# A change to a kernel

A Trainium2 kernel in Tile for eight cores. Each change is traced through the code before it is run; then its result is given, and at the end why.

## The inputs

From the reference program:

~~~python
kernel_name = 'mk_vit_tower_d1_tok_img1024_r4_9b05f6'
~~~

The reference program's inputs, by name, type and shape, before any split over the cores:

~~~text
x: bfloat16 [32, 3, 96, 96]
L0_tok_W: bfloat16 [256, 768]
L0_tok_b: bfloat16 [256]
L0_tok_cls_token: bfloat16 [1, 1, 256]
L0_tok_pos_embedding: bfloat16 [1, 37, 256]
L0_attn_Wq: bfloat16 [256, 256]
L0_attn_bq: bfloat16 [256]
L0_attn_Wk: bfloat16 [256, 256]
L0_attn_bk: bfloat16 [256]
L0_attn_Wv: bfloat16 [256, 256]
L0_attn_bv: bfloat16 [256]
L0_attn_Wo: bfloat16 [256, 256]
L0_attn_bo: bfloat16 [256]
L0_attn_gamma: bfloat16 [256]
L0_attn_beta: bfloat16 [256]
L0_ffn_switch_w: bfloat16 [256, 8]
L0_ffn_switch_b: bfloat16 [8]
L0_ffn_w1: bfloat16 [8, 256, 1024]
L0_ffn_b1: bfloat16 [8, 1024]
L0_ffn_w2: bfloat16 [8, 1024, 256]
L0_ffn_b2: bfloat16 [8, 256]
~~~

## The kernel

This version passes the check below.

~~~python
import contextlib
import numpy as np
from concourse import mybir
import concourse.bass as bass
BF = mybir.dt.bfloat16
F16 = mybir.dt.float16
F32 = mybir.dt.float32
AL = mybir.AluOpType
AF = mybir.ActivationFunctionType
AX = mybir.AxisListType
NEG = -1e30
CAP = 64
def input_shard_spec():
    return {"x": (("core_a", "core_b", "hbm"), None, None, None)}
def _consts():
    import ml_dtypes
    cols = {}
    parts = []
    off = 0
    def add(name, a):
        nonlocal off
        full = np.zeros((128, a.shape[1]), np.float32)
        full[: a.shape[0]] = a
        cols[name] = (off, a.shape[0], a.shape[1])
        parts.append(full)
        off += a.shape[1]
    p = np.arange(128)
    sel = np.zeros((39, 128))
    for c in range(128):
        t = c % 64
        if t < 37:
            sel[t, c] = 1
            sel[37, c] = 1 if t > 0 else 0
            sel[38, c] = 1 if t == 0 else 0
    add("sel", sel)
    t = np.arange(37)
    add("mask", np.where(t[None, :] > t[:, None], NEG, 0.0))
    add("maskT", np.where(t[:, None] > t[None, :], NEG, 0.0))
    add("negI", np.where((p[:, None] % 64) == t[None, :], -1.0, 0.0))
    add("blk", ((p[:, None] // 64) == (p[None, :] // 64)) * ((p[:, None] % 64) < 37) * 1.0)
    add("hmask", ((p[:, None] // 16) == np.arange(8)[None, :]) * 1.0)
    add("iota8", np.tile(np.arange(8)[None, :], (128, 1)))
    add("valid", ((p[:, None] % 64) < 37) * 1.0)
    add("tri", (p[:, None] < p[None, :]) * 1.0)
    add("off8", np.tile(np.arange(8)[None, :] * float(CAP), (128, 1)))
    s = np.arange(2 * CAP)
    ei = np.concatenate([(np.arange(8)[:, None] == (2 * k + s[None, :] // CAP)) * 1.0 for k in range(4)], 1)
    add("eind", ei)
    return np.concatenate(parts, 1).astype(ml_dtypes.bfloat16), cols
def kernel(tc, ins, outs):
    nc = tc.nc
    out = outs[0]
    x = ins["x"]
    carr, cidx = _consts()
    cdram = nc.inline_tensor(carr, name="kconsts")
    NS = 8 * CAP
    with contextlib.ExitStack() as st:
        sb = st.enter_context(tc.sbuf_pool(name="sb", bufs=1))
        ps = st.enter_context(tc.psum_pool(name="ps", bufs=7))
        fps = st.enter_context(tc.psum_pool(name="fps", bufs=1))
        def pst(shape, dt=F32):
            n = int(np.prod(shape[1:]))
            t = ps.tile([128, 2048 // (4 if dt == F32 else 2)], dt, name="bank", tag="bank")
            v = t[:, 0:n]
            if len(shape) == 3:
                v = v.rearrange("p (a b) -> p a b", b=shape[2])
            elif len(shape) == 4:
                v = v.rearrange("p (a b c) -> p a b c", b=shape[2], c=shape[3])
            return v
        xa = sb.tile([72, 1536], BF, name="xa")
        nc.sync.dma_start(out=xa[:], in_=x.rearrange("b c (hp ph) w -> (b c hp) (ph w)", ph=16))
        wsb = sb.tile([128, 2, 768], BF, name="wsb")
        for a in range(2):
            nc.scalar.dma_start(out=wsb[:, a, :], in_=ins["L0_tok_W"][a * 128: a * 128 + 128, :])
        nc.scalar.preload_act_table_set("natural_log_exp_and_others")
        cst = sb.tile([128, carr.shape[1]], BF, name="cst")
        nc.sync.dma_start(out=cst[:], in_=cdram[:, :])
        def C(name):
            o, r, w = cidx[name]
            return cst[0:r, o: o + w]
        identt = sb.tile([128, 128], BF, name="identt")
        nc.gpsimd.memset(identt[:], 1.0)
        nc.gpsimd.affine_select(out=identt[:], in_=identt[:], compare_op=AL.is_equal, fill=0.0,
                                base=0, pattern=[[-1, 128]], channel_multiplier=1)
        ident = identt[:]
        pos = sb.tile([39, 256], BF, name="pos")
        nc.gpsimd.dma_start(out=pos[0:37, :], in_=ins["L0_tok_pos_embedding"][0])
        nc.gpsimd.dma_start(out=pos[37:38, :], in_=ins["L0_tok_b"][:].unsqueeze(0))
        nc.gpsimd.dma_start(out=pos[38:39, :], in_=ins["L0_tok_cls_token"][0])
        wk = sb.tile([128, 2, 256], BF, name="wk")
        wq = sb.tile([128, 2, 256], BF, name="wq")
        wv = sb.tile([128, 2, 256], BF, name="wv")
        wo = sb.tile([128, 2, 256], BF, name="wo")
        for t, n in ((wk, "Wk"), (wq, "Wq"), (wv, "Wv"), (wo, "Wo")):
            nc.sync.dma_start(out=t[:], in_=ins["L0_attn_" + n].rearrange("(a p) k -> p a k", p=128))
        bnat = sb.tile([68, 128], BF, name="bnat")
        nc.gpsimd.dma_start(out=bnat[0:2, :], in_=ins["L0_attn_bq"].rearrange("(a p) -> a p", p=128))
        nc.gpsimd.dma_start(out=bnat[2:4, :], in_=ins["L0_attn_bk"].rearrange("(a p) -> a p", p=128))
        swt = sb.tile([128, 2, 8], BF, name="swt")
        nc.scalar.dma_start(out=swt[:], in_=ins["L0_ffn_switch_w"].rearrange("(a p) k -> p a k", p=128))
        rows = sb.tile([1, 4, 256], BF, name="rows")
        for i, (n, eng) in enumerate((("bv", nc.gpsimd), ("gamma", nc.sync), ("beta", nc.sync), ("bo", nc.gpsimd))):
            eng.dma_start(out=rows[:, i, :], in_=ins["L0_attn_" + n][:].unsqueeze(0))
        nc.sync.dma_start(out=bnat[4:68, :], in_=ins["L0_ffn_b1"].rearrange("e (a p) -> (e a) p", p=128))
        b2 = sb.tile([8, 256], BF, name="b2")
        nc.sync.dma_start(out=b2[:], in_=ins["L0_ffn_b2"][:, :])
        swb = sb.tile([1, 8], BF, name="swb")
        last_small = nc.gpsimd.dma_start(out=swb[:], in_=ins["L0_ffn_switch_b"][:].unsqueeze(0))
        w1 = []
        w2 = []
        nw = 0
        for e in range(8):
            a = sb.tile([128, 2, 1024], BF, name=f"w1_{e}")
            b = sb.tile([128, 8, 256], BF, name=f"w2_{e}")
            for t, s in ((a, ins["L0_ffn_w1"][e].rearrange("(a p) f -> p a f", p=128)),
                         (b, ins["L0_ffn_w2"][e].rearrange("(a p) d -> p a d", p=128))):
                d = nc.sync.dma_start(out=t[:], in_=s)
                nw += 1
                if nw == 1:
                    tc.add_manual_dep(d.ins, last_small.ins.name, mybir.DependencyInfo(
                        mybir.DependencyClass.Sync, mybir.DependencyReason.DATA), reason="bulk weights after the small loads")
            w1.append(a)
            w2.append(b)
        epst = sb.tile([128, 1], F32, name="epst")
        nc.vector.memset(epst[:], 1e-5)
        ones = sb.tile([128, 128], BF, name="ones")
        nc.vector.memset(ones[:], 1.0)
        xT = sb.tile([128, 6, 4, 64], BF, name="xT")
        nc.vector.memset(xT[:].rearrange("p a b c -> p (a b c)").bitcast(mybir.dt.uint32), 0)
        va = sb.tile([128, 2, 16, 17], BF, name="va")
        nc.gpsimd.memset(va[:], 1.0)
        pT = [[sb.tile([128, 296 + 32], BF, name=f"pT{g}{c}") for c in range(2)] for g in range(2)]
        for g in range(2):
            for c in range(2):
                nc.gpsimd.memset(pT[g][c][:, 296:], 1.0)
        qT = sb.tile([128, 2, 4, 64], BF, name="qT")
        nc.gpsimd.memset(qT[:], 0.0)
        iot = sb.tile([128, NS], F16, name="iot")
        ioti = sb.tile([128, NS], mybir.dt.int32, name="ioti")
        nc.gpsimd.iota(ioti[:], pattern=[[1, NS]], base=1, channel_multiplier=0)
        nc.gpsimd.tensor_copy(iot[:], ioti[:])
        validf = sb.tile([128, 1], F32, name="validf")
        nc.gpsimd.tensor_copy(validf[:], C("valid"))
        hmx = sb.tile([128, 8, 74], BF, name="hmx")
        nc.gpsimd.tensor_copy(hmx[:], C("hmask").unsqueeze(2).to_broadcast((128, 8, 74)))
        nIx = sb.tile([128, 37, 8], BF, name="nIx")
        nc.gpsimd.tensor_copy(nIx[:], C("negI").unsqueeze(2).to_broadcast((128, 37, 8)))
        zt = sb.tile([128, 512], BF, name="zt")
        nc.vector.memset(zt[:].bitcast(mybir.dt.uint32), 0)
        fbank = fps.tile([128, 512], F32, name="fbank")
        def fill(n, w=512):
            for _ in range(n):
                nc.tensor.matmul(fbank[:, 0:w], zt[:, 0:128], zt[:, 0:w], start=True, stop=True)
        DVE = mybir.EngineType.DVE
        st.enter_context(tc.manual_schedule(engines={
            mybir.EngineType.PE, mybir.EngineType.DVE, mybir.EngineType.Activation}))
        fill(7)
        xav = xa[:].rearrange("p (h ph wp pw) -> p h ph wp pw", h=2, ph=8, wp=6)
        xap = sb.tile([72, 2, 6, 8, 16], BF, name="xap")
        for h in range(2):
            nc.vector.tensor_copy(xap[:, h], xav[:, h].rearrange("p ph wp pw -> p wp ph pw"))
        xps = []
        for h in range(2):
            p = pst([128, 3, 4, 36])
            pv = p.rearrange("p c b (hp wp) -> p b c hp wp", wp=6)
            for wp in range(6):
                nc.tensor.matmul(pv[:, :, :, :, wp], xap[:, h, wp].rearrange("p a b -> p (a b)"), ident[0:72, 0:72], start=True, stop=True)
            xps.append(p)
        xTv = xT[:].rearrange("p (c h) b t -> p h c b t", h=2)
        nc.scalar.copy(xTv[:, 0, :, :, 1:37], xps[0])
        nc.vector.tensor_copy(xTv[:, 1, :, :, 1:37], xps[1])
        wT = sb.tile([128, 2, 6, 128], BF, name="wT")
        for ec in range(2):
            p = pst([128, 6, 128], BF)
            for k in range(6):
                nc.tensor.transpose(p[:, k, :], wsb[:, ec, k * 128: k * 128 + 128], ident)
            if ec == 0:
                nc.scalar.copy(wT[:, ec], p)
            else:
                nc.vector.tensor_copy(wT[:, ec], p)
        def rstd(mv, name):
            ln = sb.tile([128, 1], F32, name=name + "ln")
            nc.scalar.activation(ln[:], mv[:, 1:2], AF.Ln, bias=epst[:, 0:1])
            rs = sb.tile([128, 1], F32, name=name + "rs")
            nc.scalar.activation(rs[:], ln[:], AF.Exp, scale=-0.5)
            return rs
        def stats(src, name):
            s6 = sb.tile([128, 6], F32, name=name + "s6")
            nc.vector.bn_stats(s6[:], src)
            mv = sb.tile([128, 2], F32, name=name + "mv")
            nc.vector.bn_aggr(mv[:], s6[:])
            return mv, rstd(mv, name)
        hb = sb.tile([128, 2, 256], F32, name="hb")
        hs = [sb.tile([128, 256], F32, name=f"hs{g}") for g in range(2)]
        xnT = sb.tile([128, 2, 256], BF, name="xnT")
        h2 = sb.tile([128, 2, 256], F32, name="h2")
        xn2T = sb.tile([128, 2, 256], BF, name="xn2T")
        xn2 = sb.tile([128, 2, 256], BF, name="xn2")
        onehot = sb.tile([128, 2, 8], BF, name="onehot")
        prob = sb.tile([128, 2], F32, name="prob")
        kb = sb.tile([128, 2, 8, 148], BF, name="kb")
        kT = sb.tile([128, 2, 148], BF, name="kT")
        gb = sb.tile([128, 512], F32, name="gb")
        bcol = sb.tile([128, 68], F32, name="bcol")
        bq4 = sb.tile([128, 2], F32, name="bq4")
        G = [dict(), dict()]
        def embed(g):
            p = pst([128, 256])
            nc.tensor.matmul(p, C("sel"), pos[:], start=True, stop=False)
            for i, k in enumerate((0, 2, 4, 1, 3, 5)):
                nc.tensor.matmul(p, xT[:, k, 2 * g: 2 * g + 2, :].rearrange("p a b -> p (a b)"),
                                 wT[:, :, k, :], start=False, stop=(i == 5))
            G[g]["h"] = p
        def apply1(g):
            mv, rs = G[g]["st"]
            xn = sb.tile([128, 256], BF, name=f"xn{g}")
            nc.vector.tensor_scalar(xn[:], G[g]["h"], mv[:, 0:1], rs[:, 0:1], AL.subtract, AL.mult)
            G[g]["xn"] = xn
        def xt(g, src, dst):
            q = pst([128, 2, 128], BF)
            for c in range(2):
                nc.tensor.transpose(q[:, c, :], src[:, c * 128: c * 128 + 128], ident)
            nc.scalar.copy(dst, q)
        def cmp(k, g):
            return xnT[:, k, g * 128: g * 128 + 128].rearrange("p (i t) -> p i t", t=64)[:, :, 0:37]
        def proj(g, c):
            p = pst([128, 2, 74])
            for i, w in ((0, wk), (1, wq)):
                for k in range(2):
                    nc.tensor.matmul(p[:, i, :], w[:, k, c * 128: c * 128 + 128], cmp(k, g), start=(k == 0), stop=(k == 1))
            G[g]["p", c] = p
        def kqev(g, c):
            p = G[g]["p", c]
            kk = kT[:, c, g * 74: g * 74 + 74]
            nc.vector.tensor_scalar(kk, p[:, 0, :], bcol[:, 2 + c: 3 + c], None, AL.add)
            nc.scalar.activation(qT[:, c, 2 * g: 2 * g + 2, 0:37], p[:, 1, :].rearrange("p (i t) -> p i t", t=37),
                                 AF.Identity, bias=bq4[:, c: c + 1], scale=0.25)
            nc.vector.tensor_tensor(kb[:, c, :, g * 74: g * 74 + 74], kk.unsqueeze(1).to_broadcast((128, 8, 74)), hmx[:], AL.mult)
        def vproj(g):
            p = pst([128, 256])
            for k in range(2):
                nc.tensor.matmul(p, xnT[:, k, g * 128: g * 128 + 128], wv[:, k, :], start=(k == 0), stop=False)
            nc.tensor.matmul(p, ones[0:1, :], rows[:, 0, :], start=False, stop=True)
            nc.scalar.copy(va[:, g, :, 0:16], p.rearrange("p (h d) -> p h d", d=16))
        def scores(g, c):
            S = pst([128, 8, 37])
            nc.tensor.matmul(S, C("sel")[0:37, :], C("mask").unsqueeze(1).to_broadcast((37, 8, 37)), start=True, stop=False)
            for j in range(2):
                i = (2 * g + j) * 37
                nc.tensor.matmul(S[64 * j: 64 * j + 64], qT[:, c, 2 * g + j, :], kb[:, c, :, i: i + 37], start=False, stop=True)
            G[g]["S", c] = S
        def scoresT(g, c):
            T = pst([128, 8, 37])
            nc.tensor.matmul(T, C("sel")[0:37, :], C("maskT").unsqueeze(1).to_broadcast((37, 8, 37)), start=True, stop=False)
            for h in range(8):
                for j in range(2):
                    i = (2 * g + j) * 37
                    nc.tensor.matmul(T[64 * j: 64 * j + 37, h, :], kb[:, c, h, i: i + 37], qT[:, c, 2 * g + j, 0:37], start=False, stop=False)
            G[g]["T", c] = T
        def smax(g, c):
            m = sb.tile([128, 8], BF, name=f"m{g}{c}")
            nc.vector.tensor_reduce(m[:], G[g]["S", c], AX.X, AL.max)
            D = sb.tile([128, 37, 8], BF, name=f"D{g}{c}")
            nc.vector.tensor_tensor(D[:], m[:].unsqueeze(1).to_broadcast((128, 37, 8)), nIx[:], AL.mult)
            G[g]["D", c] = D
        def sexp(g, c):
            T = G[g]["T", c]
            nc.tensor.matmul(T, C("blk"), G[g]["D", c][:].rearrange("p t h -> p h t"), start=False, stop=True)
            nc.scalar.activation(pT[g][c][:, 0:296], T.rearrange("p a b -> p (a b)"), AF.Exp)
        def pv(g, c):
            if c == 0:
                G[g]["O"] = pst([128, 16, 17])
            O = G[g]["O"]
            for h in range(8):
                hh = c * 8 + h
                for j in range(2):
                    nc.tensor.matmul(O[64 * j: 64 * j + 64, hh, :], pT[g][c][64 * j: 64 * j + 37, h * 37: h * 37 + 64],
                                     va[64 * j: 64 * j + 37, g, hh, :], start=True, stop=True)
        def onorm(g):
            O = G[g]["O"]
            ri = sb.tile([128, 16], F32, name=f"ri{g}")
            nc.vector.reciprocal(ri[:], O[:, :, 16])
            on = sb.tile([128, 16, 16], BF, name=f"on{g}")
            nc.vector.tensor_tensor(on[:], O[:, :, 0:16], ri[:].unsqueeze(2).to_broadcast((128, 16, 16)), AL.mult)
            G[g]["on"] = on
        def oproj(g):
            oT = sb.tile([128, 2, 128], BF, name=f"oT{g}")
            xt(g, G[g]["on"][:].rearrange("p a b -> p (a b)"), oT[:])
            G[g]["oT"] = oT
        def wproj(g):
            y = pst([128, 256])
            nc.tensor.matmul(y, ones[0:1, :], rows[:, 3, :], start=True, stop=False)
            for c in range(2):
                nc.tensor.matmul(y, G[g]["oT"][:, c, :], wo[:, c, :], start=False, stop=(c == 1))
            G[g]["y"] = y
        def t1(g):
            mv, rs = G[g]["st2"]
            t = sb.tile([128, 256], F32, name=f"t1{g}")
            nc.vector.scalar_tensor_tensor(t[:], G[g]["y"], mv[:, 0:1], gb[:, 0:256], AL.subtract, AL.mult)
            G[g]["t1"] = t
        def resid(g):
            mv, rs = G[g]["st2"]
            nc.vector.scalar_tensor_tensor(h2[:, g, :], G[g]["t1"][:], rs[:, 0:1], hb[:, g, :], AL.mult, AL.add)
        def apply3(g):
            mv, rs = G[g]["st3"]
            nc.vector.tensor_scalar(xn2[:, g, :], h2[:, g, :], mv[:, 0:1], rs[:, 0:1], AL.subtract, AL.mult)
        def logits(g):
            L = pst([128, 8])
            nc.tensor.matmul(L, ones[0:1, :], swb[:], start=True, stop=False)
            for c in range(2):
                nc.tensor.matmul(L, xn2T[:, c, g * 128: g * 128 + 128], swt[:, c, :], start=False, stop=(c == 1))
            G[g]["L"] = L
        def route(g):
            L = G[g]["L"]
            m8 = sb.tile([128, 8], F32, name=f"m8{g}")
            nc.vector.max(m8[:], L)
            mi = sb.tile([128, 8], mybir.dt.uint32, name=f"mi{g}")
            nc.vector.max_index(mi[:], m8[:], L)
            mif = sb.tile([128, 1], F32, name=f"mif{g}")
            nc.vector.tensor_copy(mif[:], mi[:, 0:1])
            nc.vector.tensor_scalar(onehot[:, g, :], C("iota8"), mif[:, 0:1], validf[:, 0:1], AL.is_equal, AL.mult)
            G[g]["m8"] = m8
        def rprob(g):
            nm = sb.tile([128, 1], F32, name=f"nm{g}")
            nc.vector.tensor_scalar(nm[:], G[g]["m8"][:, 0:1], -1.0, None, AL.mult)
            ex = sb.tile([128, 8], F32, name=f"ex{g}")
            se = sb.tile([128, 1], F32, name=f"se{g}")
            nc.scalar.activation(ex[:], G[g]["L"], AF.Exp, bias=nm[:, 0:1], accum_out=se[:, 0:1])
            G[g]["se"] = se
        embed(0)
        embed(1)
        G[0]["st"] = stats(G[0]["h"], "l10")
        G[1]["st"] = stats(G[1]["h"], "l11")
        p = pst([128, 68], BF)
        nc.tensor.transpose(p, bnat[:, :], ident[0:68, 0:68])
        fill(2)
        apply1(0)
        xt(0, G[0]["xn"], xnT[:, :, 0:128])
        nc.vector.tensor_copy(bcol[:], p)
        nc.vector.tensor_scalar(bq4[:], bcol[:, 0:2], 0.25, None, AL.mult)
        apply1(1)
        proj(0, 0)
        proj(0, 1)
        kqev(0, 0)
        kqev(0, 1)
        xt(1, G[1]["xn"], xnT[:, :, 128:256])
        vproj(0)
        proj(1, 0)
        proj(1, 1)
        scores(0, 0)
        scores(0, 1)
        smax(0, 0)
        scoresT(0, 0)
        smax(0, 1)
        scoresT(0, 1)
        kqev(1, 0)
        sexp(0, 0)
        vproj(1)
        kqev(1, 1)
        sexp(0, 1)
        scores(1, 0)
        pv(0, 0)
        scores(1, 1)
        scoresT(1, 0)
        smax(1, 0)
        pv(0, 1)
        scoresT(1, 1)
        onorm(0)
        sexp(1, 0)
        smax(1, 1)
        oproj(0)
        sexp(1, 1)
        pv(1, 0)
        wproj(0)
        pv(1, 1)
        p = pst([128, 512])
        nc.tensor.matmul(p, ones[0:1, :], rows[:, 1:3, :].rearrange("p a b -> p (a b)"), start=True, stop=True)
        for g in range(2):
            nc.scalar.copy(hs[g][:], G[g]["h"])
        nc.scalar.copy(gb[:], p)
        for g in range(2):
            nc.gpsimd.tensor_tensor(hb[:, g, :], hs[g][:], gb[:, 256:512], AL.add)
        G[0]["st2"] = stats(G[0]["y"], "l20")
        onorm(1)
        oproj(1)
        t1(0)
        wproj(1)
        resid(0)
        G[0]["st3"] = stats(h2[:, 0, :], "l30")
        G[1]["st2"] = stats(G[1]["y"], "l21")
        t1(1)
        apply3(0)
        resid(1)
        xt(0, xn2[:, 0, :], xn2T[:, :, 0:128])
        G[1]["st3"] = stats(h2[:, 1, :], "l31")
        logits(0)
        route(0)
        apply3(1)
        rprob(0)
        xt(1, xn2[:, 1, :], xn2T[:, :, 128:256])
        logits(1)
        route(1)
        rprob(1)
        nc.scalar.preload_act_table_set("gelu_apprx_tanh_and_others")
        R = pst([128, 2, 8])
        nc.tensor.matmul(R[:, 0, :], C("tri"), onehot[:, 0, :], start=True, stop=True)
        nc.tensor.matmul(R[:, 1, :], ones[:], onehot[:, 0, :], start=True, stop=False)
        nc.tensor.matmul(R[:, 1, :], C("tri"), onehot[:, 1, :], start=False, stop=True)
        uu = sb.tile([128, 2, 8], F32, name="uu")
        nc.vector.scalar_tensor_tensor(uu[:], R, float(CAP), onehot[:], AL.is_lt, AL.mult)
        rr = sb.tile([128, 2, 8], F32, name="rr")
        nc.vector.scalar_tensor_tensor(rr[:], R, 1.0, C("off8").unsqueeze(1).to_broadcast((128, 2, 8)), AL.add, AL.add)
        slot = sb.tile([128, 2], F32, name="slot")
        tmp = sb.tile([128, 2, 8], F32, name="tmp")
        nc.vector.tensor_tensor(tmp[:], rr[:], uu[:], AL.mult)
        nc.vector.tensor_reduce(slot[:], tmp[:], AX.X, AL.add)
        Sel = sb.tile([128, 2, NS], BF, name="Sel")
        xsT = sb.tile([128, 2, NS], BF, name="xsT")
        H = NS // 2
        for hf in range(2):
            for g in range(2):
                nc.vector.tensor_scalar(Sel[:, g, hf * H: hf * H + H], iot[:, hf * H: hf * H + H], slot[:, g: g + 1], None, AL.is_equal)
            for k in range(2):
                p = pst([128, H])
                for g in range(2):
                    nc.tensor.matmul(p, xn2[:, g, k * 128: k * 128 + 128], Sel[:, g, hf * H: hf * H + H], start=(g == 0), stop=(g == 1))
                if k == 1:
                    nc.vector.tensor_copy(xsT[:, k, hf * H: hf * H + H], p)
                else:
                    nc.scalar.copy(xsT[:, k, hf * H: hf * H + H], p)
        for g in range(2):
            nc.vector.reciprocal(prob[:, g: g + 1], G[g]["se"][:])
        SelT = sb.tile([128, 4, 2, 128], BF, name="SelT")
        def do_selT():
            p = pst([128, 4, 256], BF)
            for k in range(4):
                for g in range(2):
                    nc.tensor.transpose(p[:, k, g * 128: g * 128 + 128], Sel[:, g, k * 128: k * 128 + 128], ident)
            nc.vector.tensor_copy(SelT[:].rearrange("p a b c -> p a (b c)"), p)
        gp = st.enter_context(tc.sbuf_pool(name="gp", bufs=3))
        Y = [pst([128, 256]) for g in range(2)]
        A = {}
        def layer1(e):
            p = pst([128, 8, CAP])
            for f in range(8):
                for k in range(2):
                    nc.tensor.matmul(p[:, f, :], w1[e][:, k, f * 128: f * 128 + 128], xsT[:, k, e * CAP: e * CAP + CAP],
                                     start=(k == 0), stop=(k == 1))
            z = gp.tile([128, 8, CAP], F32, name="z", tag="z")
            nc.vector.tensor_tensor(z[:], p, bcol[:, 4 + 8 * e: 12 + 8 * e].unsqueeze(2).to_broadcast((128, 8, CAP)), AL.add)
            a = gp.tile([128, 8, CAP], BF, name="a", tag="a", bufs=5)
            nc.scalar.activation(a[:], z[:], AF.Gelu_apprx_tanh)
            A[e] = a
        def layer2(k):
            p = pst([128, 256])
            nc.tensor.matmul(p, C("eind")[:, k * 128: k * 128 + 128], b2[:], start=True, stop=False)
            for f in range(8):
                for j in range(2):
                    nc.tensor.matmul(p[64 * j: 64 * j + 64], A[2 * k + j][:, f, :], w2[2 * k + j][:, f, :], start=False, stop=(f == 7))
            yk = gp.tile([128, 256], BF, name="yk", tag="yk")
            nc.vector.tensor_copy(yk[:], p)
            return yk
        def combine(k, yk):
            for g in range(2):
                nc.tensor.matmul(Y[g], SelT[:, k, g, :], yk[:], start=(k == 0), stop=(k == 3))
        layer1(0)
        layer1(1)
        layer1(2)
        layer1(3)
        y0 = layer2(0)
        do_selT()
        layer1(4)
        y1 = layer2(1)
        layer1(5)
        combine(0, y0)
        combine(1, y1)
        layer1(6)
        y2 = layer2(2)
        layer1(7)
        combine(2, y2)
        y3 = layer2(3)
        combine(3, y3)
        ob = sb.tile([128, 2, 256], BF, name="ob")
        for g in range(2):
            nc.vector.scalar_tensor_tensor(ob[:, g, :], Y[g], prob[:, g: g + 1], h2[:, g, :], AL.mult, AL.add)
        every = sb.tile([128, 8, 2, 256], BF, name="every")
        with tc.collective(replica_groups=[list(range(8))], shared_outs=[every[:]], sems=1) as cc:
            (recv,) = cc.sems
            inc = cc.remote_dma_broadcast_einops(every[:], ob[:], remote_sem=recv, repeat="R p g f -> S p R g f")
            cc.wait_inc(recv, inc, acquire=[every[:]])
        ov = out.rearrange("(r g j) t d -> t j (r g) d", g=2, j=2)
        for j in range(2):
            (nc.sync if j == 0 else nc.scalar).dma_start(out=ov[:, j], in_=every[64 * j: 64 * j + 37].rearrange("p r g d -> p (r g) d"))
~~~

## The check

Each version is built for the chip and then run in the instruction-level simulator with its race detector on. The run must end, and the outputs must be finite and agree with the reference within bounds. A version can fail by a data race, a semaphore race, a deadlock, NaN or inf, wrong values, a read of memory that it has not written, or a refusal by the build. The simulator fills memory that was never written with NaN and refuses most reads of bytes that still belong to an earlier tile. Tile gives a tile its slot at its first write; tiles of one tag take their slots in the order in which the code first writes them, while other ready work may be reordered; a deadlock over slots is found when the kernel is built.

## Change 1, to the kernel above

~~~diff
--- before.py
+++ after.py
@@ -10,6 +10,7 @@
 AX = mybir.AxisListType
 NEG = -1e30
 CAP = 64
+LIM = 64
 def input_shard_spec():
     return {"x": (("core_a", "core_b", "hbm"), None, None, None)}
 def _consts():
@@ -106,15 +107,17 @@
         nc.sync.dma_start(out=b2[:], in_=ins["L0_ffn_b2"][:, :])
         swb = sb.tile([1, 8], BF, name="swb")
         last_small = nc.gpsimd.dma_start(out=swb[:], in_=ins["L0_ffn_switch_b"][:].unsqueeze(0))
+        w1a = sb.tile([128, 8, 2, 1024], BF, name="w1a")
+        w2a = sb.tile([128, 8, 8, 256], BF, name="w2a")
         w1 = []
         w2 = []
         nw = 0
         for e in range(8):
-            a = sb.tile([128, 2, 1024], BF, name=f"w1_{e}")
-            b = sb.tile([128, 8, 256], BF, name=f"w2_{e}")
+            a = w1a[:, e]
+            b = w2a[:, e]
             for t, s in ((a, ins["L0_ffn_w1"][e].rearrange("(a p) f -> p a f", p=128)),
                          (b, ins["L0_ffn_w2"][e].rearrange("(a p) d -> p a d", p=128))):
-                d = nc.sync.dma_start(out=t[:], in_=s)
+                d = nc.sync.dma_start(out=t, in_=s)
                 nw += 1
                 if nw == 1:
                     tc.add_manual_dep(d.ins, last_small.ins.name, mybir.DependencyInfo(
@@ -402,12 +405,15 @@
         route(1)
         rprob(1)
         nc.scalar.preload_act_table_set("gelu_apprx_tanh_and_others")
-        R = pst([128, 2, 8])
+        R = pst([128, 3, 8])
         nc.tensor.matmul(R[:, 0, :], C("tri"), onehot[:, 0, :], start=True, stop=True)
         nc.tensor.matmul(R[:, 1, :], ones[:], onehot[:, 0, :], start=True, stop=False)
         nc.tensor.matmul(R[:, 1, :], C("tri"), onehot[:, 1, :], start=False, stop=True)
+        nc.tensor.matmul(R[:, 2, :], ones[:], onehot[:, 0, :], start=True, stop=False)
+        nc.tensor.matmul(R[:, 2, :], ones[:], onehot[:, 1, :], start=False, stop=True)
+        R, cnt = R[:, 0:2], R[:, 2]
         uu = sb.tile([128, 2, 8], F32, name="uu")
-        nc.vector.scalar_tensor_tensor(uu[:], R, float(CAP), onehot[:], AL.is_lt, AL.mult)
+        nc.vector.scalar_tensor_tensor(uu[:], R, float(LIM), onehot[:], AL.is_lt, AL.mult)
         rr = sb.tile([128, 2, 8], F32, name="rr")
         nc.vector.scalar_tensor_tensor(rr[:], R, 1.0, C("off8").unsqueeze(1).to_broadcast((128, 2, 8)), AL.add, AL.add)
         slot = sb.tile([128, 2], F32, name="slot")
@@ -430,6 +436,10 @@
                     nc.scalar.copy(xsT[:, k, hf * H: hf * H + H], p)
         for g in range(2):
             nc.vector.reciprocal(prob[:, g: g + 1], G[g]["se"][:])
+        over = sb.tile([128, 2, 8], F32, name="over")
+        nc.vector.tensor_tensor(over[:], onehot[:], uu[:], AL.subtract)
+        most = sb.tile([128, 1], mybir.dt.int32, name="most")
+        nc.vector.tensor_reduce(most[:], cnt, AX.X, AL.max)
         SelT = sb.tile([128, 4, 2, 128], BF, name="SelT")
         def do_selT():
             p = pst([128, 4, 256], BF)
@@ -463,6 +473,38 @@
         def combine(k, yk):
             for g in range(2):
                 nc.tensor.matmul(Y[g], SelT[:, k, g, :], yk[:], start=(k == 0), stop=(k == 3))
+        def overflow():
+            n_most = nc.values_load(most[0:1, 0:1], min_val=0, max_val=148)
+            with tc.If(n_most > LIM):
+                fz = sb.tile([128, 2, 256], F32, name="fz")
+                nc.vector.memset(fz[:], 0.0)
+                fa = sb.tile([128, 8, 256], BF, name="fa")
+                oT = sb.tile([8, 2, 128], BF, name="ovT")
+                fp = [pst([128, 256]) for _ in range(3)]
+                ov16 = sb.tile([128, 2, 8], BF, name="ov16")
+                nc.vector.tensor_copy(ov16[:], over[:])
+                for g in range(2):
+                    p = fp[g]
+                    nc.tensor.matmul(p[0:8, 0:128], ov16[:, g, :], ident, start=True, stop=True)
+                    nc.vector.tensor_copy(oT[:, g, :], p[0:8, 0:128])
+                    q = fp[2]
+                    nc.tensor.matmul(q, oT[:, g, :], b2[:], start=True, stop=True)
+                    nc.vector.tensor_copy(fz[:, g, :], q)
+                with tc.For_i(0, 8, 1) as e:
+                    for f in range(8):
+                        p = fp[f % 2]
+                        for k in range(2):
+                            nc.tensor.matmul(p, w1a[:, bass.ds(e, 1), k, f * 128: f * 128 + 128].rearrange("p o f -> p (o f)"),
+                                             xn2T[:, k, :], start=(k == 0), stop=(k == 1))
+                        nc.scalar.activation(fa[:, f, :], p, AF.Gelu_apprx_tanh, bias=bcol[:, bass.ds(4 + 8 * e + f, 1)])
+                    for g in range(2):
+                        q = fp[2]
+                        for f in range(8):
+                            nc.tensor.matmul(q, fa[:, f, g * 128: g * 128 + 128],
+                                             w2a[:, bass.ds(e, 1), f, :].rearrange("p o d -> p (o d)"), start=(f == 0), stop=(f == 7))
+                        nc.vector.scalar_tensor_tensor(fz[:, g, :], q, over[:, g, bass.ds(e, 1)], fz[:, g, :], AL.mult, AL.add)
+                for g in range(2):
+                    nc.vector.scalar_tensor_tensor(h2[:, g, :], fz[:, g, :], prob[:, g: g + 1], h2[:, g, :], AL.mult, AL.add)
         layer1(0)
         layer1(1)
         layer1(2)
@@ -480,6 +522,7 @@
         combine(2, y2)
         y3 = layer2(3)
         combine(3, y3)
+        overflow()
         ob = sb.tile([128, 2, 256], BF, name="ob")
         for g in range(2):
             nc.vector.scalar_tensor_tensor(ob[:, g, :], Y[g], prob[:, g: g + 1], h2[:, g, :], AL.mult, AL.add)
~~~

### Trace

1. The diff in order.
 - Hunk 1 adds `LIM = 64`, equal to `CAP`.
 - Hunk 2 replaces sixteen weight tiles by `w1a` [128,8,2,1024] and `w2a` [128,8,8,256]. `w1[e]` and `w2[e]` become slices, and the DMA destination is `t`.
 - Hunk 3 widens `R` to [128,3,8], adds two matmuls into `R[:, 2, :]`, splits `R` and `cnt`, and uses `LIM` in `uu`.
 - Hunk 4 adds `over` (F32, [128,2,8]) and `most` (int32, [128,1]), two DVE instructions.
 - Hunk 5 defines `overflow()`: a register load, a `tc.If`, a `tc.For_i`, three tiles of tag `bank`, and tiles `fz`, `fa`, `ovT`, `ov16`.
 - Hunk 6 calls it between `combine(3, y3)` and `ob`.

2. Weight slices. `w1a[:, e]` is [128,2,1024], the shape the old tile had; the source `(a p) f -> p a f` is [128,2,1024]. `w2a[:, e]` is [128,8,256], matching its source. For e=0, 3 and 7 the `w1a` byte ranges per partition are 0..4095, 12288..16383 and 28672..32767, disjoint. `layer1` reads `w1[e][:, k, ...]` and `layer2` reads `w2[...][:, f, :]`, both 3-D indices on 3-D views. Each read therefore has its own DMA as writer. Bytes are unchanged: 8 × (4096 + 4096) = 65536 per partition.

3. Space. New bytes per partition: `over` 64, `most` 4, `fz` 2048, `fa` 4096, `ovT` 512, `ov16` 32, about 6.6 KiB before padding. The largest others are weights 64 KiB, `every` 8 KiB, `z` 6 KiB, `a` 5 KiB, `kb` 4.6 KiB. A rough sum of the whole kernel is near 150 KiB, against about 208 KiB usable. No space fault.

4. `R` in one bank. Three columns groups of 8 fp32 are 96 bytes. Could `start=True` on `R[:, 2, :]` spoil the earlier groups? The Trainium skill's PSUM page says that such a matmul clears the written bits of the whole bank, not the data. Groups 0 and 1 are already finished when group 2 opens, and nothing adds to them afterwards. Group 2's second matmul finds its own columns set and adds. The three groups run in sequence, so none is open beside another.

5. `cnt` value. `ones[:]` is 128×128, so each partition receives the column sums of `onehot` for both groups: the token count per expert. Padding rows are zero through `validf`. The maximum is at most 4 × 37 = 148, which fits `max_val=148`. bf16 zeros and ones summed in fp32 are exact. `R[:, 0:2]` keeps [128,2,8], the shape of `onehot`, so `uu` and `rr` read what they read before. `LIM` equals 64, so `uu` is the same.

6. Does the longer life of the `R` bank block a slot? `cnt` is now read after the four `xsT` banks and after `nc.vector.reciprocal(prob...)`. The four `p` tiles plus `R` are 5 of 7 slots, and the attention banks before them have their last readers earlier in DVE and ACT order: `hs` copies for `h`, `t1` for `y`, `rprob` for `L`. The DVE reduce that frees `R` waits only for `cnt` and earlier DVE work, all of which needs at most those banks. `do_selT` and `layer1` claim slots later. No cycle.

7. `over` and `most`. `tensor_tensor(over, onehot, uu, subtract)` has both inputs in SBUF starting at partition 0. `tensor_reduce(most, cnt, X, max)` has one PSUM input and an int32 SBUF output. Is an int32 result a low-precision accumulation? A maximum selects and does not accumulate, and counts are integers far below 2^24. Legal by the printed rules, and the value is exact.

8. Slots in `overflow()`. `Y[0]` and `Y[1]` are first written in `combine(0, y0)` and stay until `ob`. By the call all `layer1` and `layer2` banks have readers that precede: `z` adds, `yk` copies. Two held plus three of `fp` is 5 of 7. `fbank` is in its own pool. Inside the branch `fp[0]`, `fp[1]`, `fp[2]` are first written in that order by PE: g=0 writes `fp[0]` then `fp[2]`, then g=1 writes `fp[1]`. That order is `fp[0], fp[2], fp[1]`, unlike the tile() calls, but a slot follows the first write and all three fit. Closed by the count.

9. Branch head by hand. `ov16[:, g, :]` is [128,8] stationary, `ident` is [128,128] moving: output 8×128, stored to `p[0:8, 0:128]`. `oT[:, g, :]` is [8,128] and `b2` is [8,256], so `q` is [128,256]: the second-layer bias of overflowing tokens. Both groups of `fz` are then written. `ov16` and `oT` are written before use.

10. Loop by hand. e=0, f=0: `w1a[:, ds(0,1), 0, 0:128]` is [128,1,128], flattened to [128,128]; `xn2T[:, k, :]` is [128,256], both groups written by `xt`. Output 1 KiB of one bank. f=1 uses `fp[1]`; f=2 returns to `fp[0]`, where the tracked ACT read of f=0 must finish first. Bias column is `4 + 8*e + f`: 4 at the first trip, 4+24+5=33 at e=3,f=5, 67 at e=7,f=7, within 68 columns. `fa` gets all eight f before the second product. For g=0 and g=1 `fp[2]` is rewritten after the DVE read. `over[:, g, ds(e,1)]` is [128,1], F32. `fz` is the only SBUF stream beside that scalar; both begin in quadrant 0.

11. Is `fa` at e=1 racing with PE reads at e=0? Tile's default loop back edge drains and makes an all-engine barrier, so no access crosses it. Registers for `e` serve PE, ACT and DVE operands. Whether a register offset is accepted in a pointer scalar or bias is not in the printed lines; the Trainium skill does not forbid it. The same holds for `values_load` and `tc.If` inside `manual_schedule`. These remain build risks, without a printed violation.

12. Result either way. Not taken: `h2`, `Y` and `prob` are untouched, and `ob` computes as before. Taken: a token with R ≥ 64 has `uu` 0, slot 0, so no `Sel` column and nothing in `Y`; `fz` supplies w2·gelu + b2 for that expert alone, and `h2` receives `fz*prob`. Other tokens have `over` 0 and gain zero, with finite `fz`. `h2` updated in place is same-address and is ordered before `ob`. ACT uses `Gelu_apprx_tanh`, the set already loaded.

13. The collective. Could cores that take different branches miss each other? `tc.collective` lies outside the branch, so all eight cores reach it; a slow core only delays the wait. Its semaphore and `every` are unchanged.

14. Weighing. No certain fault was met: shapes, slots, bits and values close. The riskiest new access is the dynamic read of `w1a`, closed by the sixteen tracked DMA writes into that tile and by `ds(e,1)` with e at most 7. The residue is acceptance of dynamic operands and branch under the manual order, a build matter. The forecast is a pass.

Verdict before the run: it passes the check (chance of passing: 72 in 100).

### Result

The version passed the check.

## Why change 1 passed

A near version deadlocked:

~~~text
concourse.bass_interp.DeadlockException: Deadlock detected!
Tile bank_968 (needed by I-961, BassTileConditionalBlock from kernel.py::477) is waiting for a slot of tag 'bank' (without tag= or offset=, a tile's tag is its name) of pool 'ps' (bufs=7); only 2 of that tag's slots are held (by bank_679, bank_680), but this control-flow block can't start until as many are free as its body uses.
If the tiles on a line above must be live at the same time, raise bufs= for their tag or give some of them another tag.
Core 0, ins I-1047, InstTensorScalarPtr from kernel.py::526 deadlocked waiting for instruction I-1044, InstTensorScalarPtr from kernel.py::505 to complete in instruction I-1047
[cut]
~~~

From that version to this one (the hunks that bear on the fault; 2 others are left out):

~~~diff
--- before.py
+++ after.py
@@ -475,21 +476,22 @@
         def overflow():
             n_most = nc.values_load(most[0:1, 0:1], min_val=0, max_val=148)
-            with tc.If(n_most > CAP):
+            with tc.If(n_most > LIM):
                 fz = sb.tile([128, 2, 256], F32, name="fz")
                 nc.vector.memset(fz[:], 0.0)
                 fa = sb.tile([128, 8, 256], BF, name="fa")
                 oT = sb.tile([8, 2, 128], BF, name="ovT")
+                fp = [pst([128, 256]) for _ in range(3)]
                 ov16 = sb.tile([128, 2, 8], BF, name="ov16")
                 nc.vector.tensor_copy(ov16[:], over[:])
                 for g in range(2):
-                    p = pst([128, 128], BF)
-                    nc.tensor.transpose(p[0:8], ov16[:, g, :], ident)
-                    nc.vector.tensor_copy(oT[:, g, :], p[0:8])
-                    q = pst([128, 256])
+                    p = fp[g]
+                    nc.tensor.matmul(p[0:8, 0:128], ov16[:, g, :], ident, start=True, stop=True)
+                    nc.vector.tensor_copy(oT[:, g, :], p[0:8, 0:128])
+                    q = fp[2]
                     nc.tensor.matmul(q, oT[:, g, :], b2[:], start=True, stop=True)
                     nc.vector.tensor_copy(fz[:, g, :], q)
                 with tc.For_i(0, 8, 1) as e:
                     for f in range(8):
-                        p = pst([128, 256])
+                        p = fp[f % 2]
                         for k in range(2):
                             nc.tensor.matmul(p, w1a[:, bass.ds(e, 1), k, f * 128: f * 128 + 128].rearrange("p o f -> p (o f)"),
@@ -497,5 +499,5 @@
                         nc.scalar.activation(fa[:, f, :], p, AF.Gelu_apprx_tanh, bias=bcol[:, bass.ds(4 + 8 * e + f, 1)])
                     for g in range(2):
-                        q = pst([128, 256])
+                        q = fp[2]
                         for f in range(8):
                             nc.tensor.matmul(q, fa[:, f, g * 128: g * 128 + 128],
~~~

The easiest place to break was the claim on `bank` slots by the conditional block. The near version's message says that the block "can't start until as many are free as its body uses", with only two of seven slots held, by `bank_679` and `bank_680`. Those two are likely `Y[0]` and `Y[1]`, which stay live until `ob`. That leaves five.

The near body called `pst` afresh in `overflow()`: two per `g` in the head (four), eight in the `f` loop and two in the last `g` loop, fourteen in all. The message does not print the body's count; since the block could not start, that count must be above the five free slots, even though few of those fourteen tiles need be live together. Nothing inside the block can free a slot before it starts, and `ob` waits behind the block.

`fp = [pst([128, 256]) for _ in range(3)]` makes three tiles, and `fp[g]`, `fp[f % 2]` and `fp[2]` reuse them, so 2 + 3 = 5 of 7. The rule comes from the message. The switch from a bf16 `transpose` to an F32 `matmul` against `ident` lets the head share those F32 banks. `LIM` equals `CAP`, so it changes no value here.

Whether this run took the branch is not shown.

On a chip. No chip run of this version is shown, and a pass in the simulator leaves that open.

The trace in hindsight. The forecast was right. Step 8 decided it: "Two held plus three of `fp` is 5 of 7" is the count the message's rule asks for, though the step did not state that the block needs all its slots before it starts.

Step 3's "about 6.6 KiB" recounts as 64 + 4 + 2048 + 4096 + 512 + 32 = 6756 bytes, so it stands. Step 10's column 67 also recounts correctly. Step 8 contradicts itself: its words that `fp[0]`, `fp[1]`, `fp[2]` "are first written in that order" are false, and the order it gives next, `fp[0], fp[2], fp[1]`, is the right one. Step 14 is false where it counts "sixteen tracked DMA writes into that tile": `w1a` receives eight, one for each `e`, and the other eight go to `w2a`. Neither slip changes the forecast.

Step 11 rested on a guess about dynamic bias and scalar operands and about `values_load` and `tc.If` under the manual schedule; the pass settles that the build accepts them. Execution of the branch's arithmetic stays unproved, because no printed line shows a count above 64.

To carry over. When a Tile `If` body takes PSUM tiles from a shared tag, count the tiles the body uses rather than those live at once, and add the slots held across the block; a sum within `bufs` is the safe bound, since the message does not print how the body's use is counted.
